# A change to a kernel

A Trainium2 kernel in raw Bass. Each change is traced through the code before it is run; then its result is given, and at the end why.

## The kernel

This version passes the check below. Parts that the changes do not touch are left out, as marked.

~~~python
import concourse.bass as bass
from concourse import mybir
from contextlib import ExitStack
class Step:
    def __init__(self, i, c, unroll, total):
        if isinstance(i, int):
            i, c = 0, i * unroll + c
        self.i, self.c, self.unroll, self.total = i, c, unroll, total
        self.peeled = isinstance(i, int)
    def live(self, lag=0):
        return not self.peeled or 0 <= self.c - lag < self.total
    def has(self, lag):
# ... lines 13 to 19 left out
def alone(eng, passed):
    eng.sem_inc(passed, 1)
def run_steps(eng, body, unroll, total, first, last_lag, ahead):
    begin = -(-first // unroll)
# ... lines 24 to 31 left out
def load_group(eng, by_src, er, rq, nxt, s, k, TB, T, done, indices):
    P, C, Q = er.shape[0], er.shape[3], er.shape[0] // TB
    start, n = k * TB * P, min(TB, T - k * TB)
    rows = by_src[start:start + n * P, :].rearrange("(t p) w -> p t w", p=P)
    eng.dma_start(er[:, s, 0:n, :], rows[:, :, 0:C]).then_inc(indices, 16)
    for t in range(n):
        tile = by_src[start + t * P:start + (t + 1) * P, :].rearrange("(q r) w -> r q w", r=Q)
        eng.dma_start(rq[t * Q:(t + 1) * Q, s, :, :], tile).then_inc(done, 16)
    eng.dma_start(nxt[:, s, 0:n], by_src[start + 1:start + n * P + 1, 0:1].rearrange("(t p) w -> p (t w)", p=P),
# ... lines 41 to 45 left out
def gnn_kernel(nc, x, src, dst, attr3, attr32, attr5, w_rs, w_rp, w_rd, w_pp, w_pd,
# ... lines 47 to 51 left out
    P = 128
    N, F = x.shape
# ... lines 54 to 56 left out
    TB = 4
    BLOCK = TB * P
    NB = -(-N // BLOCK)
    ND = 8
    FILL = 4
    NA = NB - ND
# ... lines 63 to 69 stand in the diff
    assert CHUNKS * CH == T
# ... lines 71 to 76 stand in the diff
    C_RBF = C_D + ND5
    W = C_RBF + NRBF
    Q = P // TB
    assert NRBF == Q and C_RBF <= Q
    SRC_ROWS = T * P + 1
    SIDES = 2
    SPARE = 1 + TB + SIDES
    PAD = N
    LOW = 256
    HIGH = PAD // LOW + 1
    xb_view = lambda row, dram: dram[row, :].rearrange("(p t) f -> p t f", t=TB)
    ctx = ExitStack()
    with ctx:
# ... lines 90 to 93 left out
        by_low = nc.dram_tensor("edges_by_low", [P * T, W], fp32, kind="Internal").ap()
        by_src = nc.dram_tensor("edges_by_src", [SRC_ROWS, W], fp32, kind="Internal").ap()
        htab = nc.dram_tensor("node_h", [N, F], fp32, kind="Internal").ap()
        ysum = nc.dram_tensor("node_sums", [N + SPARE * P, F], fp32, kind="Internal").ap()
# ... lines 98 to 100 left out
        ones_h = sb("ones_h", [P, P], bf16)
        digits_h = sb("digits_h", [P, LOW], bf16)
        column = sb("column", [P, LOW])
# ... lines 104 to 120 left out
        quad = ctx.enter_context(nc.psum_tensor("quad", [P, TB, 512], fp32))
        psum = [quad[:, j, :] for j in range(TB)] + [ctx.enter_context(nc.psum_tensor(f"bank{i}", [P, 512], fp32))[:, :] for i in range(TB, 8)]
# ... lines 123 to 135 left out
        def rows_there(k):
            each = 16 * (TB + 2)
            short = 16 * (TB - (T - k * TB)) if k == G - 1 and T - k * TB < TB else 0
            return each * (k // U + 1) - (0 if k % U else 16) - short
# ... lines 140 to 143 left out
        pay = psb("pay", [P, T, W])
        st_src = psb("st_src", [P, T], i32)
        st_dst = psb("st_dst", [P, T], i32)
        st3 = psb("st3", [P, T, NP3])
        st5 = psb("st5", [P, T, ND5])
        st32 = psb("st32", [P, T, NRBF])
        digit_i = psb("digit_i", [P, T], i32)
        digit_f = psb("digit_f", [P, T])
        onehot = psb("onehot", [P, T, LOW], bf16)
        counts_h = psb("counts_h", [P, LOW], bf16)
        total = psb("total", [P, LOW])
        base = psb("base", [P, LOW])
        picked = psb("picked", [P, CH, LOW], bf16)
        rank_f = psb("rank_f", [P, T])
        rank_i = psb("rank_i", [P, T], i32)
        equal = psb("equal", [P, CHUNKS, CH, CH])
        earlier = psb("earlier", [P, CH, CH])
        corr = psb("corr", [P, T])
# ... lines 162 to 169 left out
        at = P * T
        left = max(SRC_ROWS - at, 0)
        while left:
            each = 3 if left >= 3 else 1
            parts = min(P, left // each)
            groups.append((at, parts, each))
            at += parts * each
            left -= parts * each
        def load_parts(dram, tile, eng, s, per):
            n = 0
            cut = FULL_P // 16 * 16
            flat = dram.rearrange("e c -> (e c)") if len(dram.shape) == 2 else dram
            for lo, hi, size in ((0, cut, T), (cut, FULL_P, T), (FULL_P, FULL_P + 1, REST)):
                if hi > lo and size:
                    first = lo * T * per
                    eng.dma_start(tile[lo:hi, 0:size * per],
                                  flat[first:first + (hi - lo) * size * per].rearrange("(p c) -> p c", p=hi - lo)).then_inc(s, 16)
                    n += 1
            return n
# ... lines 189 to 196 stand in the diff
                    if self.chunks + 5 * c // 2 + lag == k:
                        return c
                return None
        def at(b):
            return slice(N - BLOCK, N) if b == NB - 1 else slice(b * BLOCK, (b + 1) * BLOCK)
        def first_stage():
# ... lines 203 to 213 stand in the diff
            st_done, ln_done, xc_done, nrm_v, nrm_a = (sem("n_" + s) for s in (
                "stats_done", "norm_steps_done", "centred", "rectified_by_vector", "rectified_by_scalar"))
            xT_done, s1_done, a_done, s2_done, b_done, s3_done, o_done, row_done = (sem("n_" + s) for s in (
                "xT_done", "s1_done", "a_done", "s2_done", "b_done", "s3_done", "o_done", "row_done"))
            s_w, s_w2, s_cst, s_staged, s_src, s_edges, s_pay, s_init, s_dve = (sem(s) for s in (
                "weights_in", "edge_weights_in", "constants_made", "stages_cleared", "src_in", "edges_in",
                "payload_made", "tables_initialised", "constants_derived"))
            s_back = [sem(f"sorted_by_low_in{i}") for i in range(len(PIECES))]
            s_corr, s_oh, s_count, s_counts, s_total, s_base, s_run, s_pick, s_rank = (sem(s) for s in (
                "corrections_made", "onehots_made", "counts_done", "counts_read", "totals_done",
                "bases_made", "running_counts", "ranks_picked", "rank_indices_made"))
            s_scat = [sem(f"scattered{i}") for i in range(CH)]
            s_digit, s_equal = sem("digit_steps"), sem("equal_steps")
            s_scan = sem("scan_steps")
# ... lines 228 to 235 stand in the diff
                    blocks = []
                elif k == moved + 1:
                    blocks = list(range(blocks[0] - 1, blocks[-1] + 1))
# ... lines 239 to 248 stand in the diff
                return TB if any(ps.alone[0] <= k <= ps.alone[1] for ps in passes) else TB // 2
            def by_vector(n):
# ... lines 251 to 263 stand in the diff
                eng.wait_ge(nrm_v, by_vector(NB))
                eng.wait_ge(nrm_a, NB)
            ring_x_in = [(x_in[s], 16 * len(range(s, NB, NX))) for s in range(4 + ND, 8 + ND)]
            ring_stored = [(h_stored[s], 16 * len(range(s, NB, 4))) for s in range(4)]
            late_x_in = [(x_in[s], 16 * len(range(s, NB, NX))) for s in range(4, 4 + ND)]
            def kept_rows(d):
                return xin[:, 4 + d, :, :].rearrange("p t f -> p (t f)")
            def sync(sp):
                def load_x(b):
                    s = b % NX
                    if b >= NX:
                        if by_vector(b - NX + 1):
                            sp.wait_ge(nrm_v, by_vector(b - NX + 1))
                        sp.wait_ge(nrm_a, b - NX + 1)
                    sp.dma_start(xin[:, s, :, :], xb_view(at(b), x)).then_inc(x_in[s], 16)
                def store(b):
                    s = b % 4
                    sp.wait_ge(row_done, b + 1)
                    if b == NB - 1:
                        sp.wait_ge(stored[(b - 1) % 4], 16 * ((b - 1) // 4 + 1))
                    sp.dma_start(xb_view(at(b), ysum), rowout[:, s, :, :]).then_inc(stored[s], 16)
                def store_h(b):
# ... lines 286 to 288 left out
                        sp.wait_ge(nrm_v, by_vector(b + 1))
                    if b == NB - 1:
                        sp.wait_ge(h_stored[(b - 1) % 4], 16 * ((b - 1) // 4 + 1))
                    sp.dma_start(xb_view(at(b), htab), xn[:, s, :, :]).then_inc(h_stored[s], 16)
                load_x(0)
# ... lines 294 to 305 stand in the diff
                    load_x(b)
                sp.wait_ge(s_staged, 2)
                n_rest = 0
                for dram, tile, per in ((dst, st_dst, 1), (attr3, st3, NP3), (attr5, st5, ND5), (attr32, st32, NRBF)):
                    flat = tile[:, :] if per == 1 else tile[:, :, :].rearrange("p t c -> p (t c)")
                    n_rest += load_parts(dram, flat, sp, s_edges, per)
                assert n_rest == N_REST
                for b in range(8, NX):
                    load_x(b)
                store_h(0)
                store_h(1)
                for k in range(2, NB + 4):
# ... lines 318 to 324 stand in the diff
                        sp.dma_start(wpp_sb[:, :], w_pp).then_inc(s_w2, 16)
                        sp.dma_start(wpd_sb[:, :], w_pd).then_inc(s_w2, 16)
                        for j in range(TB):
                            for n, w in enumerate((w_rp, w_rd, w_rs)):
                                sp.dma_start(wr_sb[j * Q:j * Q + NRBF, n, :], w).then_inc(s_w2, 16)
                    if k == 10:
                        for row, parts, each in groups:
                            sp.dma_start(by_src[row:row + parts * each, :].rearrange("(p t) w -> p t w", t=each),
                                         padrow[0:parts, 0:each, :]).then_inc(s_init, 16)
# ... lines 334 to 344 left out
                    if NX <= k + NX - 2 < NB:
                        load_x(k + NX - 2)
                for s in s_scat:
                    sp.wait_ge(s, 2 * 16 * CHUNKS)
                sp.wait_ge(s_init, 16 * (-(-SPARE // TB) + len(groups) + ND))
                with nc.allow_non_contiguous_dma(reason="one word of each row"):
                    for g in (0, 1):
                        load_group(sp, by_src, er, rq, nxt, g, g, TB, T, rows_in[g], rows_in[g] if g else first_index_in)
            def gpsimd(pool):
# ... lines 354 to 359 left out
                def scatter(ps, c):
                    pool.wait_ge(s_rank, ps.n * CHUNKS + c + 1)
                    for j in range(CH):
                        t = c * CH + j
                        keep_pace(ps, t)
# ... lines 365 to 390 stand in the diff
                nc.gpsimd.tensor_copy(pay[:, :, C_D:C_RBF], st5[:, :, :])
                nc.gpsimd.tensor_copy(pay[:, :, C_RBF:W], st32[:, :, :]).then_inc(s_pay, 1)
                pool.wait_ge(s_pay, 1)
                for c in range(CHUNKS):
                    scatter(passes[0], c)
                for s in s_scat:
                    pool.wait_ge(s, 16 * CHUNKS)
                for i, (lo, hi) in enumerate(PIECES):
                    nc.gpsimd.dma_start(pay[:, lo:hi, :], by_low.rearrange("(p t) w -> p t w", t=T)[:, lo:hi, :]).then_inc(s_back[i], 16)
# ... lines 400 to 402 left out
                for c in range(CHUNKS):
                    scatter(passes[1], c)
                for s in s_scat:
                    pool.wait_ge(s, 2 * 16 * CHUNKS)
                for b in range(NB - 4, NB):
# ... lines 408 to 411 left out
            def vector(dve):
                def stats(b, lo, hi):
                    s = b % NX
                    if lo == 0:
                        dve.wait_ge(x_in[s], 16 * (b // NX + 1))
                    for j in range(lo, hi):
                        last = nc.vector.bn_stats(stat[:, b % 32, j, :], xin[:, s, j, :])
                    if hi == TB:
                        last.then_inc(st_done, 1)
                def norm_step(B, i):
                    b, n = batches[B]
                    q, w, at0 = B % 2, n * TB, B * LN_OPS
# ... lines 424 to 433 left out
                    elif i == 2:
                        V_.tensor_tensor(t[0], st[:, :, 1], st[:, :, 4], ALU.add).then_inc(ln_done, 1)
                    elif i == 3:
                        V_.tensor_tensor(t[2], st[:, :, 2], st[:, :, 5], ALU.add).then_inc(ln_done, 1)
                    elif i == 4:
                        V_.tensor_tensor(t[1], t[1], t[1], ALU.mult).then_inc(ln_done, 1)
                    elif i == 5:
                        V_.tensor_scalar(mean, t[0], 0.5, None, ALU.mult).then_inc(ln_done, 1)
                    elif i == 6:
                        V_.scalar_tensor_tensor(out=t[1], in0=t[1], scalar=F / 4.0, in1=t[2], op0=ALU.mult, op1=ALU.add).then_inc(ln_done, 1)
                    elif i == 7:
                        V_.tensor_scalar(t[2], t[1], 1.0 / F, EPS, ALU.mult, ALU.add).then_inc(ln_done, 1)
                    elif i == 8:
                        V_.tensor_scalar(t[3], t[1], -0.5 / F, -0.5 * EPS, ALU.mult, ALU.add).then_inc(ln_done, 1)
                    elif i == 9:
                        V_.tensor_single_scalar(t[4].bitcast(i32), t[2].bitcast(i32), 1, op=ALU.arith_shift_right).then_inc(ln_done, 1)
                    elif i == 10:
                        V_.tensor_scalar(t[5].bitcast(i32), t[4].bitcast(i32), -1.0, float(0x5f3759df), ALU.mult, ALU.add).then_inc(ln_done, 1)
                    elif i in (11, 14, 17):
                        V_.tensor_tensor(t[0], t[5], t[5], ALU.mult).then_inc(ln_done, 1)
                    elif i in (12, 15, 18):
                        V_.tensor_tensor(t[0], t[0], t[3], ALU.mult).then_inc(ln_done, 1)
                    elif i in (13, 16):
                        V_.scalar_tensor_tensor(out=t[5], in0=t[0], scalar=1.5, in1=t[5], op0=ALU.add, op1=ALU.mult).then_inc(ln_done, 1)
                    elif i == 19:
                        if B >= 2:
                            last = batches[B - 2][0] + batches[B - 2][1]
# ... lines 461 to 463 left out
                        V_.scalar_tensor_tensor(out=r, in0=t[0], scalar=1.5, in1=t[5], op0=ALU.add, op1=ALU.mult).then_inc(ln_done, 1)
                    elif i == 20:
                        V_.scalar_tensor_tensor(out=nb, in0=mean, scalar=-1.0, in1=r, op0=ALU.mult, op1=ALU.mult).then_inc(ln_done, 1)
                def centre(b):
                    if b < NB and by_scalar(b) < TB:
                        B = batch_of(b)
                        q, i, s, d = B % 2, (b - batches[B][0]) * TB, b % NX, TB - by_scalar(b)
                        dve.wait_ge(ln_done, (B + 1) * LN_OPS)
# ... lines 472 to 474 left out
                        nc.vector.tensor_tensor(xn[:, b % 4, 0:d, :], xin[:, s, 0:d, :],
                                                means[:, q, i:i + d].unsqueeze(2).to_broadcast([P, d, F]), ALU.subtract).then_inc(xc_done, 1)
                def rectify(b):
                    if b < NB and by_scalar(b) < TB:
                        B = batch_of(b)
                        q, i, d = B % 2, (b - batches[B][0]) * TB, TB - by_scalar(b)
                        dve.wait_ge(xc_done, by_vector(b + 1))
                        nc.vector.scalar_tensor_tensor(out=xn[:, b % 4, 0:d, :], in0=xn[:, b % 4, 0:d, :], scalar=0.0,
                                                       in1=rnorm[:, q, i:i + d].unsqueeze(2).to_broadcast([P, d, F]),
                                                       op0=ALU.max, op1=ALU.mult).then_inc(nrm_v, 1)
                def digits(ps, i):
                    lo, hi = PIECES[i] if ps.n else (0, T)
                    steps = 2 + 3 * i if ps.n else 0
                    if ps.n == 0:
                        dve.wait_ge(s_src, 16 * N_SRC)
                        nc.vector.tensor_single_scalar(digit_i[:, :], st_src[:, :], LOW - 1, op=ALU.bitwise_and).then_inc(s_digit, 1)
                    else:
                        dve.wait_ge(s_back[i], 16)
                        nc.vector.tensor_copy(digit_i[:, lo:hi], pay[:, lo:hi, 0]).then_inc(s_digit, 1)
                        dve.wait_ge(s_digit, steps + 1)
                        steps += 1
                        nc.vector.tensor_single_scalar(digit_i[:, lo:hi], digit_i[:, lo:hi], LOW.bit_length() - 1,
                                                       op=ALU.arith_shift_right).then_inc(s_digit, 1)
                    dve.wait_ge(s_digit, steps + 1)
# ... lines 499 to 513 stand in the diff
                        for t in range(OH * g, OH * (g + 1)):
                            for i, (lo, hi) in enumerate(PIECES):
# ... lines 516 to 522 stand in the diff
                    dve.wait_ge(s_total, ps.n + 1)
                    w = ps.width
                    nc.vector.tensor_copy(total[:, 0:w], BANK_COUNT[:, 0:w]).then_inc(s_scan, 1)
                    dve.wait_ge(s_scan, ps.n + 1)
                    nc.vector.tensor_tensor_scan(base[:, 1:w], total[:, 0:w - 1], zeros[:, 0:w - 1], 0.0, ALU.add, ALU.add).then_inc(s_base, 1)
                def picks(ps, c, tiles, between):
                    n = ps.n
                    dve.wait_ge(s_run, n * CHUNKS + c + 1)
                    for j in tiles:
                        t = c * CH + j
                        nc.vector.scalar_tensor_tensor(
                            out=picked[:, j, 0:ps.width], in0=BANK_RUN[:, 0:ps.width], scalar=1.0, in1=onehot[:, t, 0:ps.width],
                            op0=ALU.mult, op1=ALU.mult, accum_out=rank_f[:, t:t + 1]).then_inc(s_pick, 1)
                        between()
                def ranks(ps, c, tiles):
                    n = ps.n
                    if CH - 1 in tiles:
                        cols = slice(c * CH, (c + 1) * CH)
                        dve.wait_ge(s_pick, (n * CHUNKS + c + 1) * CH)
                        dve.wait_ge(s_corr, n + 1)
                        nc.vector.scalar_tensor_tensor(out=rank_i[:, cols], in0=rank_f[:, cols], scalar=0.0, in1=corr[:, cols],
                                                       op0=ALU.add, op1=ALU.add).then_inc(s_rank, 1)
                n_chain = [0]
                def link(ins):
                    n_chain[0] += 1
                    ins.then_inc(s_dve, 1)
                    dve.wait_ge(s_dve, n_chain[0])
                dve.wait_ge(s_cst, 1)
                link(nc.vector.tensor_scalar(ident[:, :], column[:, 0:P], part[:, 0:1], None, ALU.is_equal))
                nc.vector.tensor_copy(digits_h[:, :], column[:, :])
                nc.vector.tensor_scalar(ident_h[:, :], column[:, 0:P], part[:, 0:1], None, ALU.is_equal)
# ... lines 554 to 562 stand in the diff
                        if todo:
                            norm_step(*todo.pop(0))
                    centre(k + 1)
# ... lines 566 to 572 stand in the diff
                    if not blocks:
                        rectify(k + 1)
                    if pick:
                        picks(*pick, next_norm_step)
# ... lines 577 to 583 stand in the diff
                    if pick:
# ... lines 585 to 591 stand in the diff
                            totals(ps)
                    if k == 9:
                        for j in range(TB):
                            nc.vector.tensor_scalar(trash_by_tile[:, j:j + 1], part[:, :], float(N + (1 + j) * P), None, ALU.add)
                        for j in range(SIDES):
                            nc.vector.tensor_scalar(trash_by_side[:, j:j + 1], part[:, :], float(N + (1 + TB + j) * P), None, ALU.add)
                        nc.vector.tensor_copy(row_i4[:, :], part[:, :]).then_inc(s_dve, 1)
                    if k == 10:
                        dve.wait_ge(s_dve, 3)
                        nc.vector.tensor_single_scalar(row_i4[:, :], row_i4[:, :], Q - 1, op=ALU.bitwise_and).then_inc(s_dve, 1)
                        dve.wait_ge(s_dve, 4)
                        nc.vector.tensor_copy(row_4[:, :], row_i4[:, :]).then_inc(s_dve, 1)
                    if k == 11:
                        dve.wait_ge(s_dve, 5)
                        nc.vector.tensor_scalar(p_rows[:, :], row_4[:, :], float(C_D), None, ALU.is_lt)
                        nc.vector.tensor_scalar(below[:, :], row_4[:, :], float(C_RBF), None, ALU.is_lt).then_inc(s_dve, 1)
                    if k == 12:
                        dve.wait_ge(s_dve, 6)
                        nc.vector.tensor_scalar(d_rows[:, :], row_4[:, :], float(C_D), below[:, 0:1], ALU.is_ge, ALU.mult)
                        nc.vector.scalar_tensor_tensor(out=p_rows[:, :], in0=row_4[:, :], scalar=float(C_P), in1=p_rows[:, :],
                                                       op0=ALU.is_ge, op1=ALU.mult).then_inc(s_dve, 1)
            def scalar(act):
                def norm(b, j):
                    if b < NB and TB - by_scalar(b) <= j < TB:
                        B = batch_of(b)
                        q, i, s = B % 2, (b - batches[B][0]) * TB + j, b % NX
                        act.wait_ge(ln_done, (B + 1) * LN_OPS)
                        if b >= 4:
                            act.wait_ge(xT_done, min(b - 3, NK))
                            if j == TB - by_scalar(b):
                                act.wait_ge(h_stored[b % 4], 16 * (b // 4))
                        ins = nc.scalar.activation(xn[:, b % 4, j, :], xin[:, s, j, :], ACT.Relu,
# ... lines 624 to 630 stand in the diff
                for k in range(NB + 3):
                    if k < NK:
                        act.wait_ge(xT_done, k + 1)
                        if k >= 3:
                            act.wait_ge(a_done, k - 2)
                        nc.scalar.activation(s1[:, k % 3, :], BANK_X[k % 4][:, :], ACT.Silu).then_inc(s1_done, 1)
# ... lines 637 to 647 left out
                    if 0 <= k - 2 < NK:
                        act.wait_ge(b_done, k - 1)
                        if k - 2 >= NA:
                            act.wait_ge(nrm_v, by_vector(NB - NB % NX + 4 + FILL))
                        elif k >= 5:
# ... lines 653 to 661 left out
            def tensor(pe):
                start = dict(stop=True, skip_group_check=True)
                def counts(ps, k, place):
                    for g, where in enumerate(ps.counted_at):
                        if where == (k, place):
                            pe.wait_ge(s_oh, ps.n * (T // OH) + g + 1)
                            for t in range(OH * g, OH * (g + 1)):
                                last = nc.tensor.matmul(BANK_COUNT[:, 0:ps.width], ident_h[:, :], onehot[:, t, 0:ps.width], start=t == 0, **start)
                            if g == T // OH - 1:
                                last.then_inc(s_count, 1)
                def seeds(ps):
                    pe.wait_ge(s_counts, ps.n + 1)
                    nc.tensor.matmul(BANK_COUNT[:, 0:ps.width], ones_h[:, :], counts_h[:, 0:ps.width], start=True, **start).then_inc(s_total, 1)
                    nc.tensor.matmul(BANK_RUN[:, 0:ps.width], before_h[:, :], counts_h[:, 0:ps.width], start=True, **start)
                def running(ps, c):
                    pe.wait_ge(s_pick, (ps.n * CHUNKS + c) * CH)
                    for t in range((c - 1) * CH, c * CH):
                        last = nc.tensor.matmul(BANK_RUN[:, 0:ps.width], ident_h[:, :], onehot[:, t, 0:ps.width], start=False, **start)
                    last.then_inc(s_run, 1)
                pe.wait_ge(s_dve, 1)
                for k in range(NK + 2):
# ... lines 683 to 692 left out
                    for ps in passes:
                        if k == ps.chunks:
                            pe.wait_ge(s_base, ps.n + 1)
                            nc.tensor.matmul(BANK_RUN[:, 0:ps.width], ident[:, :], base[:, 0:ps.width], start=False, **start).then_inc(s_run, 1)
                        elif ps.chunk(k):
# ... lines 698 to 705 left out
                    if k == 1:
                        pe.wait_ge(s_dve, 2)
                    for ps in passes:
# ... lines 709 to 713 left out
                    for ps in passes:
                        if k == ps.seeded_at:
# ... lines 716 to 724 left out
                    for ps in passes:
                        counts(ps, k, 1)
            def made(eng):
                eng.wait_ge(s_w2, 16 * (5 + 3 * TB))
                eng.wait_ge(s_dve, 7)
# ... lines 730 to 734 left out
        def rows_of(k):
            def at(lag):
                if k.peeled and k.c - lag == NB - 1:
# ... lines 738 to 743 left out
        def final_stored(eng, stored, before):
            for b in range(NB - 4, NB):
                eng.wait_ge(stored[b % 4], before[b % 4] + 16 * (b // 4 + 1))
        def final_stage(edges_added, late_done, late_s3_of, ring_x_in, ring_stored):
# ... lines 748 to 765 left out
            def squares(k, lag=0):
                upto = k.c - lag
                if k.peeled:
                    return sum(c % 4 in SQUARE for c in range(min(upto + 1, NA)))
                return (k.i + upto // 4) * len(SQUARE) + sum(s <= upto % 4 for s in SQUARE)
            def others(k, lag=0):
                upto = k.c - lag
                if k.peeled:
                    return upto + 1 - squares(k, lag)
                return (k.i + upto // 4) * (4 - len(SQUARE)) + sum(s not in SQUARE for s in range(upto % 4 + 1))
# ... lines 776 to 782 left out
            def steps(eng, body):
                run_steps(eng, body, 4, NB, LAG + 4, LAG, AHEAD)
            def sync(sp):
                def load_x(k, lag):
                    if k.live(lag):
                        s = k.slot(lag)
                        if k.has(lag + 4):
                            sp.wait_ge(row_done, k.n(lag + 3))
                            alone(sp, passed)
                        sp.dma_start(xin[:, s, :, :], xb_view(rows_of(k)(lag), x)).then_inc(x_in[s], 16)
                def load_y(k, lag):
                    if k.live(lag):
                        s = k.slot(lag)
                        if k.has(lag + 4):
# ... lines 797 to 800 left out
                            alone(sp, passed)
# ... lines 802 to 820 left out
            def vector(dve):
# ... lines 822 to 828 left out
                def residual(k, lag):
                    if k.live(lag) and in_squares(k, lag):
# ... lines 831 to 833 left out
                        nc.vector.scalar_tensor_tensor(out=square_of(s), in0=BANK_X[s][:, :], scalar=b2_sb[:, m:m + 1], in1=square_of(s),
                                                       op0=ALU.add, op1=ALU.add).then_inc(h_done, 1)
                def body(k):
# ... lines 837 to 839 left out
                    if k.live(3):
# ... lines 841 to 845 left out
                        nc.vector.tensor_tensor(rowout[:, q, :, :].rearrange("p t f -> p (t f)"), BANK_O[:, :],
                                                xin[:, q, :, :].rearrange("p t f -> p (t f)"), ALU.add).then_inc(row_done, 1)
# ... lines 848 to 937 left out
        with nc.Block() as block:
            @block.sync
            def _(sp):
# ... lines 941 to 943 left out
            def _(pool):
# ... lines 945 to 947 left out
            def _(dve):
# ... lines 949 to 951 left out
            def _(act):
# ... lines 953 to 955 left out
            def _(pe):
                for stage in (node, edges, final):
                    stage[4](pe)
def edge_phase(nc, env):
# ... lines 960 to 963 left out
    P, F, TB, G, T, W, Q, NRBF, BLOCK = (env[n] for n in ("P", "F", "TB", "G", "T", "W", "Q", "NRBF", "BLOCK"))
    C_P, C_D, C_RBF, NP3, ND5 = (env[n] for n in ("C_P", "C_D", "C_RBF", "NP3", "ND5"))
    htab, by_src, ysum, psum, quad, sb = (env[n] for n in ("htab", "by_src", "ysum", "psum", "quad", "sb"))
# ... lines 967 to 974 left out
    xin, xb_view, at, NA, ND, FILL, h_made, late_x_in = (
        env[n] for n in ("xin", "xb_view", "at", "NA", "ND", "FILL", "h_made", "late_x_in"))
# ... lines 977 to 990 left out
    same = sb("same", [P, TB, P])
# ... lines 992 to 1057 left out
    def sync(sp):
# ... lines 1059 to 1087 left out
        def load_src_row(k):
            if k < G:
# ... lines 1090 to 1093 left out
                sp.dma_start(srow[:, s, 0:e], src_row[0:1, k * BLOCK:k * BLOCK + e].to_broadcast([P, e])).then_inc(srow_in[s], 16)
# ... lines 1095 to 1136 left out
    def gpsimd(pool):
# ... lines 1138 to 1147 left out
        def add_rows(t):
            if 0 <= t < G:
                pool.wait_ge(u_done, t + 1)
                pool.wait_ge(row_done, t + 1)
                for j in range(tiles(t)):
                    if t >= 1:
                        pool.wait_ge(added[j], 16 * t)
                    nc.gpsimd.indirect_dma_start(
                        out=ysum, out_offset=bass.IndirectOffsetOnAxis(ap=row_i[:, t % 2, j:j + 1], axis=0),
                        in_=urow[:, t % 2, j, :], in_offset=None, compute_op=ALU.add).then_inc(added[j], 16)
# ... lines 1158 to 1163 left out
        for n, side in enumerate((1, 0)):
            pool.wait_ge(item_done, n + 1)
            nc.gpsimd.indirect_dma_start(
                out=ysum, out_offset=bass.IndirectOffsetOnAxis(ap=item_row[0:NT, side:side + 1], axis=0),
                in_=item_out[0:NT, side, :], in_offset=None, compute_op=ALU.add).then_inc(item_added, 16)
    def vector(dve):
# ... lines 1170 to 1193 left out
        def residual(k, m):
            if k < G:
# ... lines 1196 to 1199 left out
                nc.vector.scalar_tensor_tensor(out=h2[:, m, 0:e], in0=BANK_B[:, 0:e], scalar=b2_sb[:, MLP[m]:MLP[m] + 1],
                                               in1=hT[:, k % 2, 0:e], op0=ALU.add, op1=ALU.add).then_inc(h2_done, 1)
        def message(k, m):
            if k < G:
# ... lines 1204 to 1213 left out
                nc.vector.tensor_tensor(dest[:, 0:e], BANK_O[:, 0:e], gate[:, m, 0:e], ALU.mult).then_inc(msg_done, 1)
        def masks(t):
            if 0 <= t < G:
# ... lines 1217 to 1223 left out
                nc.vector.tensor_tensor(same[:, 0:n, :], srow[:, t % 2, 0:n * P].rearrange("p (t e) -> p t e", t=n),
                                        src.unsqueeze(2).to_broadcast([P, n, P]), ALU.is_equal).then_inc(same_done, 1)
                dve.wait_ge(seg_ps, t + 1)
                dve.wait_ge(same_done, t + 1)
                nc.vector.tensor_tensor(gram[:, 0:n, :, :], quad[:, 0:n, 0:2 * P].rearrange("p t (a e) -> p t a e", a=2),
                                        same[:, 0:n, :].unsqueeze(2).to_broadcast([P, n, 2, P]), ALU.mult).then_inc(gram_done, 1)
                nc.vector.tensor_copy(first_last[:, 0:n, 0], same[:, 0:n, 0])
                nc.vector.tensor_tensor(first_last[:, 0:n, 1], same[:, 0:n, P - 1], same[:, 0:n, 0], ALU.is_gt).then_inc(fl_done, 1)
# ... lines 1232 to 1234 left out
                nc.vector.tensor_tensor(bw[:, 0:n, :, :], er[:, s, 0:n, C_P:C_RBF].unsqueeze(3).to_broadcast([P, n, NC, SIDES]),
                                        first_last[:, 0:n, :].unsqueeze(2).to_broadcast([P, n, NC, SIDES]), ALU.mult).then_inc(bw_done, 1)
                nc.vector.tensor_tensor(edge[:, 0:n], first_last[:, 0:n, 0], first_last[:, 0:n, 1], ALU.add).then_inc(idx, 1)
        def rows(t):
            if 0 <= t < G:
# ... lines 1240 to 1246 left out
                nc.vector.tensor_tensor(row_f[:, 0:n], row_f[:, 0:n], keep[:, 0:n], ALU.mult).then_inc(idx, 1)
                dve.wait_ge(idx, 4 * t + 4)
                nc.vector.tensor_tensor(row_i[:, t % 2, 0:n], row_f[:, 0:n], trash_by_tile[:, 0:n], ALU.add).then_inc(row_done, 1)
        def products(t, j):
            if 0 <= t < G and j < tiles(t):
# ... lines 1252 to 1254 left out
                nc.vector.tensor_tensor(prod[:, j, :, :], BANK_T[j % 2][:, 0:2 * F].rearrange("p (a f) -> p a f", a=2),
                                        AB[:, j, :, :].rearrange("p (a b) f -> p a b f", b=2)[:, :, 0, :], ALU.mult).then_inc(prod_done, 1)
        def sums(t):
            if 0 <= t < G:
# ... lines 1259 to 1262 left out
                nc.vector.tensor_tensor(allsum[:, 0, 0:n, :], prod[:, 0:n, 0, :], prod[:, 0:n, 1, :], ALU.add).then_inc(part_done, 1)
                dve.wait_ge(part_done, t + 1)
                dve.wait_ge(msg_done, 3 * t + 3)
                nc.vector.tensor_tensor(allsum[:, 1, 0:n, :], allsum[:, 0, 0:n, :], msg[:, t % 2, 0:n, :], ALU.add).then_inc(sum_done, 1)
        def key_masks():
# ... lines 1268 to 1274 left out
            nc.vector.tensor_tensor(item_one[0:NT, :], keys[0:NT, 0:1], keys[0:NT, 1:2], ALU.is_equal).then_inc(key_done, 1)
# ... lines 1276 to 1279 left out
            nc.vector.tensor_tensor(item_f[0:NT, :], item_f[0:NT, :], item_ends[0:NT, :], ALU.mult).then_inc(key_done, 1)
            dve.wait_ge(key_done, 7)
            nc.vector.tensor_tensor(item_row[0:NT, :], item_f[0:NT, :], trash_by_side[0:NT, :], ALU.add).then_inc(item_rows, 1)
# ... lines 1283 to 1287 left out
        def own_last_segments():
# ... lines 1289 to 1297 left out
            nc.vector.tensor_tensor(item_out[0:NT, 1, :], prods[:, 0, :], items_s[0:NT, 1, :], ALU.add).then_inc(item_done, 1)
        def joined_segments():
# ... lines 1300 to 1308 left out
            nc.vector.tensor_tensor(item_out[0:NT, 0, :], prods[:, 0, :], BANK_AB[0:NT, 0:F], ALU.add).then_inc(item_done, 1)
# ... lines 1310 to 1441 left out
    def tensor(pe):
# ... lines 1443 to 1555 left out
        def key_rows():
            pe.wait_ge(keys_in, 48)
            nc.tensor.transpose(BANK_O[0:NT, 0:NT], keys[0:NT, 0:1].to_broadcast([NT, NT]), ident[0:NT, 0:NT]).then_inc(key_ps, 1)
        def border_totals():
# ... lines 1560 to 1563 left out
            pe.wait_ge(prod_done, T)
# ... lines 1565 to 1668 left out
~~~

## The check

Each version is built for the chip and then run in the instruction-level simulator with its race detector on. The run must end, and the outputs must be finite and agree with the reference within bounds. A version can fail by a data race, a semaphore race, a deadlock, NaN or inf, wrong values, a read of memory that it has not written, or a refusal by the build. The simulator fills memory that was never written with NaN and refuses most reads of bytes that still belong to an earlier tile.

## Change 1, to the kernel above

~~~diff
--- before.py
+++ after.py
@@ -63,7 +63,7 @@
     NK = NA + FILL
     NX = 20
     CH = 7
-    OH = 14
+    OH = 7
     PIECES = ((0, 28), (28, 56), (56, 98))
     T = -(-E // P)
     CHUNKS = T // CH
@@ -71,6 +71,7 @@
     FULL_P = E // T
     assert T <= 256 and T % OH == 0 and PIECES[-1][1] == T
     REST = E - FULL_P * T
+    assert FULL_P == P - 1 and REST
     G = -(-T // TB)
     C_P = 2
     C_D = C_P + NP3
@@ -189,8 +190,9 @@
         N_SRC = 3
         N_REST = 12
         class Pass:
-            def __init__(self, n, made_at, counted_at, seeded_at, chunks, alone, dram, width):
+            def __init__(self, n, made_at, counted_at, seeded_at, picked_at, chunks, alone, dram, width):
                 self.n, self.made_at, self.counted_at, self.seeded_at = n, made_at, counted_at, seeded_at
+                self.picked_at = picked_at
                 self.chunks, self.scatters, self.alone, self.dram, self.width = chunks, chunks, alone, dram, width
             def chunk(self, k, lag=0):
                 for c in range(CHUNKS):
@@ -203,11 +205,13 @@
             m = 0
             BANK_X = (psum[0], psum[1], psum[2], psum[6])
             BANK_A, BANK_COUNT, BANK_RUN, BANK_O = psum[3], psum[4], psum[5], psum[7]
-            passes = (Pass(0, {0: (0, 3), 1: (3, 7)}, ((1, 0), (1, 0), (1, 0), (2, 0), (2, 0), (2, 0), (2, 0)), 2, 4, (0, 2), by_low, LOW),
-                      Pass(1, {48: (0, 7)}, ((49, 0), (49, 1), (50, 0), (50, 1), (51, 0), (51, 1), (52, 0)), 52, 53, (48, 53), by_src, HIGH))
+            places = ((1, 0), (1, 1), (2, 0), (2, 1), (2, 1), (3, 0), (3, 1), (3, 1), (3, 1), (4, 0), (4, 0), (4, 0), (4, 0), (4, 0))
+            again = tuple(p for p in ((50, 0), (50, 1), (51, 0), (51, 1), (52, 0), (52, 1), (53, 0)) for _ in range(2))
+            passes = (Pass(0, {0: (0, 14)}, places, 4, 3, 5, (0, 5), by_low, LOW),
+                      Pass(1, {49: (0, 14)}, again, 53, 54, 54, (49, 54), by_src, HIGH))
             LN_OPS = 20
             LARGE = 32
-            batches = [(0, 2), (2, 2)] + [(b, 4) for b in range(4, LARGE, 4)] + [(b, min(8, NB - b)) for b in range(LARGE, NB, 8)]
+            batches = [(b, 4) for b in range(0, LARGE, 4)] + [(b, min(8, NB - b)) for b in range(LARGE, NB, 8)]
             x_in = [sem(f"n_x_in{i}") for i in range(NX)]
             stored = [sem(f"n_stored{i}") for i in range(4)]
             h_stored = [sem(f"h_stored{i}") for i in range(4)]
@@ -228,8 +232,8 @@
             def batch_of(b):
                 return next(i for i, (s, n) in enumerate(batches) if s <= b < s + n)
             def stats_at(k):
-                early = ((2, 3), (4, 5, 6, 7), (8, 9), (10, 11), (12, 13), (14,), (15,))
-                upto = [k + 9 + min(max(k - 7, 0) // 2, 5) for k in (k - 1, k)]
+                early = ((4, 5, 6, 7), (8, 9), (10,), (11,), (), (12,), (13, 14), (15,))
+                upto = [k + 8 + min(max(k - 8, 0) // 2, 6) for k in (k - 1, k)]
                 blocks = list(early[k] if k < len(early) else range(upto[0] + 1, upto[1] + 1))
                 moved = min(passes[1].made_at)
                 if k == moved:
@@ -239,10 +243,16 @@
                 return [b for b in blocks if b < NB]
             def norm_steps_at(k):
                 for B, (b, n) in enumerate(batches):
-                    first, steps = ((0, 1), (0, 1), (1, 1), (3, 3))[B] if B < 4 else (b - 5, 4) if b <= LARGE else (b - 6, 5)
-                    if B and first <= k < first + steps:
+                    if B == 1:
+                        todo = {0: range(1, LN_OPS + 1)}
+                    elif B == 2:
+                        todo = {3: range(1, CH + 1), 4: range(CH + 1, LN_OPS + 1)}
+                    else:
+                        first, steps = (b - 5, 4) if b <= LARGE else (b - 6, 5)
                         each = -(-LN_OPS // steps)
-                        return [(B, i) for i in range(1, LN_OPS + 1) if (i - 1) // each == k - first]
+                        todo = {first + n: range(1 + each * n, 1 + min(each * (n + 1), LN_OPS)) for n in range(steps)}
+                    if B and k in todo:
+                        return [(B, i) for i in todo[k]]
                 return []
             def by_scalar(b):
                 k = max(b - 1, 0)
@@ -251,13 +261,17 @@
                 return sum(by_scalar(b) < TB for b in range(n))
             def picks_at(k):
                 for ps in passes:
-                    if k == ps.chunks:
+                    if k == ps.picked_at:
                         return ps, 0, range(CH)
                     for half in (0, 1):
                         c = ps.chunk(k, half)
                         if c:
                             return ps, c, ((0, 1, 2, 3), (4, 5, 6))[half]
                 return None
+            def same_digits(n):
+                d = digit_f[:, :].rearrange("p (c j) -> p c j", j=CH)
+                nc.vector.tensor_tensor(equal[:, :, :, :], d.unsqueeze(3).to_broadcast([P, CHUNKS, CH, CH]),
+                                        d.unsqueeze(2).to_broadcast([P, CHUNKS, CH, CH]), ALU.is_equal).then_inc(s_equal, 1)
             def h_made(eng):
                 for b in range(NB - 4, NB):
                     eng.wait_ge(h_stored[b % 4], 16 * (b // 4 + 1))
@@ -294,12 +308,12 @@
                 load_x(1)
                 sp.wait_ge(s_staged, 1)
                 assert load_parts(src, st_src[:, :], sp, s_src, 1) == N_SRC
+                load_x(2)
+                load_x(3)
                 sp.dma_start(w1_sb[:, m, :], w1[m, :, :]).then_inc(s_w, 16)
                 with nc.allow_non_contiguous_dma(reason="biases to partitions"):
                     sp.dma_start(b1_sb[:, :], b1.rearrange("m k -> k m"), allow_slow_non_contiguous=True).then_inc(s_w, 16)
                     sp.dma_start(b2_sb[:, :], b2.rearrange("m k -> k m"), allow_slow_non_contiguous=True).then_inc(s_w, 16)
-                load_x(2)
-                load_x(3)
                 sp.dma_start(w2_sb[:, m, :], w2[m, :, :]).then_inc(s_w, 16)
                 sp.dma_start(wo_sb[:, m, :], wout[m, :, :]).then_inc(s_w, 16)
                 for b in range(4, 8):
@@ -318,7 +332,7 @@
                     if k < NB:
                         store_h(k)
                     if k == 6:
-                        sp.wait_ge(s_cst, 4)
+                        sp.wait_ge(s_cst, 5)
                         sp.dma_start(w1_sb[:, m + 1:, :], w1[m + 1:, :, :].rearrange("m k n -> k m n")).then_inc(s_w2, 16)
                         sp.dma_start(w2_sb[:, m + 1:, :], w2[m + 1:, :, :].rearrange("m k n -> k m n")).then_inc(s_w2, 16)
                         sp.dma_start(wo_sb[:, m + 1:, :], wout[m + 1:, :, :].rearrange("m k n -> k m n")).then_inc(s_w2, 16)
@@ -365,26 +379,38 @@
                         nc.gpsimd.indirect_dma_start(
                             out=ps.dram, out_offset=bass.IndirectOffsetOnAxis(ap=rank_i[:, t:t + 1], axis=0),
                             in_=pay[:, t, :], in_offset=None).then_inc(s_scat[j], 16)
+                nc.gpsimd.memset(st_src[:, REST:T], PAD).then_inc(s_staged, 1)
                 nc.gpsimd.iota(column[:, :], [[1, LOW]], base=0, channel_multiplier=0,
                                allow_small_or_imprecise_dtypes=True)
                 nc.gpsimd.iota(part[:, :], [[0, 1]], base=0, channel_multiplier=1,
-                               allow_small_or_imprecise_dtypes=True)
+                               allow_small_or_imprecise_dtypes=True).then_inc(s_cst, 1)
+                pool.wait_ge(s_dve, 2)
                 nc.gpsimd.memset(zeros[:, :], 0.0).then_inc(s_cst, 1)
-                nc.gpsimd.memset(st_src[:, :], PAD).then_inc(s_staged, 1)
-                nc.gpsimd.memset(st_dst[:, :], 0)
-                nc.gpsimd.memset(st3[:, :, :], 0.0)
-                nc.gpsimd.memset(st5[:, :, :], 0.0)
-                nc.gpsimd.memset(st32[:, :, :], 0.0).then_inc(s_staged, 1)
-                nc.gpsimd.memset(ones_h[:, :], 1.0)
+                nc.gpsimd.memset(st_dst[:, REST:T], 0)
+                nc.gpsimd.memset(st3[:, REST:T, :], 0.0)
+                nc.gpsimd.memset(st5[:, REST:T, :], 0.0)
+                nc.gpsimd.memset(st32[:, REST:T, :], 0.0).then_inc(s_staged, 1)
                 nc.gpsimd.memset(earlier[:, :, :], 0.0).then_inc(s_cst, 1)
-                pool.wait_ge(s_cst, 2)
+                pool.wait_ge(s_cst, 3)
                 for j in range(1, CH):
                     nc.gpsimd.memset(earlier[:, j, 0:j], 1.0)
+                nc.gpsimd.memset(ones_h[:, :], 1.0)
                 nc.gpsimd.memset(padrow[:, :, :], 0.0)
                 nc.gpsimd.memset(base[:, 0:1], 0.0).then_inc(s_cst, 1)
-                pool.wait_ge(s_cst, 3)
+                pool.wait_ge(s_cst, 4)
+                pool.wait_ge(s_equal, 1)
+                nc.gpsimd.tensor_tensor(equal[:, :, :, :], equal[:, :, :, :],
+                                        earlier[:, :, :].unsqueeze(1).to_broadcast([P, CHUNKS, CH, CH]), ALU.mult).then_inc(s_equal, 1)
+                same = equal[:, :, :, :].rearrange("p c j i -> p (c j) i")
+                pool.wait_ge(s_equal, 2)
+                nc.gpsimd.tensor_tensor(same[:, :, 0:3], same[:, :, 0:3], same[:, :, 3:6], ALU.add).then_inc(s_equal, 1)
+                pool.wait_ge(s_equal, 3)
+                nc.gpsimd.tensor_tensor(same[:, :, 0], same[:, :, 0], same[:, :, 1], ALU.add).then_inc(s_equal, 1)
+                pool.wait_ge(s_equal, 4)
+                nc.gpsimd.tensor_tensor(corr[:, :], same[:, :, 0], same[:, :, 2], ALU.add).then_inc(s_corr, 1)
                 nc.gpsimd.memset(padrow[:, :, 0:1], float(PAD)).then_inc(s_cst, 1)
                 pool.wait_ge(s_edges, 16 * N_REST)
+                pool.wait_ge(s_oh, T // OH)
                 nc.gpsimd.tensor_copy(pay[:, :, 0:1], st_src[:, :].unsqueeze(2))
                 nc.gpsimd.tensor_copy(pay[:, :, 1:2].bitcast(i32), st_dst[:, :].unsqueeze(2))
                 nc.gpsimd.tensor_copy(pay[:, :, C_P:C_D], st3[:, :, :])
@@ -499,15 +525,10 @@
                     nc.vector.tensor_copy(digit_f[:, lo:hi], digit_i[:, lo:hi]).then_inc(s_digit, 1)
                     dve.wait_ge(s_digit, steps + 2)
                 def corrections(ps):
-                    n = ps.n
-                    d = digit_f[:, :].rearrange("p (c j) -> p c j", j=CH)
-                    nc.vector.tensor_tensor(equal[:, :, :, :], d.unsqueeze(3).to_broadcast([P, CHUNKS, CH, CH]),
-                                            d.unsqueeze(2).to_broadcast([P, CHUNKS, CH, CH]), ALU.is_equal).then_inc(s_equal, 1)
-                    dve.wait_ge(s_equal, 2 * n + 1)
-                    dve.wait_ge(s_cst, 3)
+                    dve.wait_ge(s_equal, 4 + 1)
                     nc.vector.tensor_tensor(equal[:, :, :, :], equal[:, :, :, :],
                                             earlier[:, :, :].unsqueeze(1).to_broadcast([P, CHUNKS, CH, CH]), ALU.mult).then_inc(s_equal, 1)
-                    dve.wait_ge(s_equal, 2 * n + 2)
+                    dve.wait_ge(s_equal, 4 + 2)
                     nc.vector.tensor_reduce(corr[:, :], equal[:, :, :, :].rearrange("p c j i -> p (c j) i"), AX.X, ALU.add).then_inc(s_corr, 1)
                 def onehots(ps, k, between):
                     for g in range(*ps.made_at[k]):
@@ -516,7 +537,7 @@
                                 if ps.n and t == lo:
                                     digits(ps, i)
                             last = nc.vector.tensor_scalar(onehot[:, t, 0:ps.width], digits_h[:, 0:ps.width], digit_f[:, t:t + 1], None, ALU.is_equal)
-                            if t % 2:
+                            if t % 2 or ps.n == 0:
                                 between()
                         last.then_inc(s_oh, 1)
                 def totals(ps):
@@ -554,9 +575,12 @@
                 nc.vector.tensor_scalar(before_h[:, :], column[:, 0:P], part[:, 0:1], None, ALU.is_gt).then_inc(s_dve, 1)
                 for b in (0, 1):
                     stats(b, 0, TB)
+                digits(passes[0], 0)
+                same_digits(0)
+                for b in (2, 3):
+                    stats(b, 0, TB)
                 for i in range(1, LN_OPS + 1):
                     norm_step(0, i)
-                digits(passes[0], 0)
                 for k in range(NB):
                     blocks, todo, pick = stats_at(k), norm_steps_at(k), picks_at(k)
                     def next_norm_step():
@@ -566,7 +590,7 @@
                     for b in blocks:
                         for j in range(TB):
                             stats(b, j, j + 1)
-                            if k >= 7 and k != min(passes[1].made_at) + 1:
+                            if k >= 8 and k != min(passes[1].made_at) + 1:
                                 next_norm_step()
                         if b == blocks[0]:
                             rectify(k + 1)
@@ -577,7 +601,8 @@
                     for ps in passes:
                         if k in ps.made_at:
                             onehots(ps, k, next_norm_step)
-                        if k == max(ps.made_at) + (3 if ps.n else 1):
+                        if ps.n and k == max(ps.made_at) + 3:
+                            same_digits(ps.n)
                             corrections(ps)
                     while todo:
                         next_norm_step()
@@ -585,7 +610,7 @@
                         ranks(*pick)
                     for ps in passes:
                         if k == max(ps.made_at) + 1:
-                            dve.wait_ge(s_cst, 3)
+                            dve.wait_ge(s_cst, 4)
                             dve.wait_ge(s_count, ps.n + 1)
                             nc.vector.tensor_copy(counts_h[:, 0:ps.width], BANK_COUNT[:, 0:ps.width]).then_inc(s_counts, 1)
                         if k == max(ps.made_at) + 2:
@@ -624,7 +649,7 @@
                                                    bias=nbias[:, q, i:i + 1], scale=rnorm[:, q, i:i + 1])
                         if j == TB - 1:
                             ins.then_inc(nrm_a, 1)
-                act.wait_ge(s_cst, 1)
+                act.wait_ge(s_cst, 2)
                 nc.scalar.activation(warm[:, :], zeros[:, 0:1], ACT.Silu)
                 for j in range(TB):
                     norm(0, j)
~~~

### Trace

1. The hunks in order.
 - `OH = 7` sets the group size of `s_oh`.
 - An assert on `FULL_P` and `REST`.
 - `Pass` gains `picked_at`.
 - Pass 0 and pass 1 get new `made_at`, count places (BANK_COUNT), seed, chunk and `alone` numbers; `batches` starts with fours.
 - `stats_at` and `norm_steps_at` get a new schedule (`stat`, `ln_done`).
 - `picks_at` uses `picked_at`; `same_digits` writes `equal` and increments `s_equal`.
 - Sync issues blocks 2 and 3 earlier and waits `s_cst` 5.
 - Pool clears only columns `REST:T`, has a new `s_cst` order, computes pass 0's `corr` itself, and waits `s_dve` and `s_oh`.
 - `corrections` serves pass 1 only; `between()` runs at each `t` in pass 0.
 - The vector prologue and loop conditions change; scalar waits `s_cst` 2.

2. Group counts. T = 98 by the last piece, so T // OH = 14. `places` has 1+1+1+2+1+3+5 = 14 entries, `again` 7*2 = 14, and `made_at` (0, 14) covers all. Piece starts 0, 28, 56 are tile indices met by `t == lo`. The PE waits `ps.n * 14 + g + 1`, matching one `s_oh` increment per seven tiles. Closed.

3. Staging. Does a partition keep unwritten columns? `load_parts` fills partitions 0 to 111 and 112 to 126 with T columns and partition 127 with REST; the assert fixes FULL_P at 127. The memset of `REST:T` on all partitions covers the tail of 127. The loads overwrite it after `s_staged` 1 (st_src) or 2 (others), the latter increment standing on the last of the memsets. The shape of E is left out, but T = 98 gives E in 12417..12544 and only E above 12446 satisfies the new assert; this stays a small residual risk.

4. `s_cst` now steps: 1 part iota, 2 zeros, 3 earlier cleared, 4 base, 5 padrow column.
 - Vector reads `column` and `part` after 1. One Pool core finishes its share of an instruction before starting the next, so the increment on `part` covers `column`.
 - Scalar reads `zeros` after 2; the vector scan reads it after `wait_ge(s_cst, 4)` at k = 1.
 - `ones_h` precedes 4, and PE seeds wait `s_counts`, which follows that wait. Sync waits 5 before using `padrow`.
 - Pool waits `s_dve` 2, which vector reaches from `s_cst` 1 alone: no cycle.

5. Pool's correction. Are the operands legal? All are SBUF with at most three free dims, and the partition is never crossed. `equal` is [P,14,7,7]; `earlier[j, i]` is 1 for i < j <= 6, so i = 6 is always 0. Adding 3:6 into 0:3, then 1 into 0, then 2 gives the sum over i = 0..5, equal to the old reduction. Small integers in fp32 are exact. Each stage waits `s_equal` 1, 2, 3, 4 in turn, and `earlier` is complete by `s_cst` 4. Values are right.

6. Can different increments meet an `s_equal` wait? Vector gives 1, Pool 2, 3, 4. Vector's next `same_digits(1)` is at k = 52, after `ranks` at k = 3 waited `s_corr` 1, which follows Pool's last read of `equal`. It then gives 5, waits 5, gives 6, waits 6. `s_corr` 2 comes from vector after it saw 1. This closes on `dve.wait_ge(s_corr, n + 1)`. `digit_f` is rewritten at k = 49 and only vector reads it; its reads up to k = 0 are covered by vector's `s_count` 1 wait at k = 1, which follows `s_oh` 14, and `s_digit` 2 + 3i is still right.

7. Start of the vector engine. Stats 0, 1, digits, `same_digits`, stats 2, 3, then batch 0 (blocks 0..3): all stats precede the steps. k = 0: stats 4..7, then onehots with 98 calls of `between` for 20 steps of batch 1. k = 1: stats 8, 9; k = 2: 10; k = 3: 11, then seven batch-2 steps in seven picks; k = 4: 13 steps, with `blocks` empty and `rectify` taken by `if not blocks`. k = 5..7: stats 12, 13, 14, 15; batch 3 runs at 7..10 with no interleaving at 7.

8. Is a later batch ever started before its stats? `upto(8)` = 16, `upto(10)` = 19, batch 16 starts at 11. Batch 20 starts at 15, `upto(14)` = 25. Batch 32 starts at 27, `upto(26)` = 40. Batch 40 starts at 34, `upto(33)` = 47. Batch 56 starts at 50: the block-63 stats move from 49 to 50, and the condition `k != min(passes[1].made_at) + 1` stops interleaving there. Closed.

9. Deadlock in pass 0. Vector k = 1 waits `s_count` 1, emitted by PE at (4, 0). PE then needs normed blocks through about 4; with `alone` (0, 5) blocks 0..6 are wholly scalar's, and `ln_done` for 0..7 is complete at vector k = 0. Scalar's `h_stored` waits depend on sync, which waits only `s_staged` 2 and norms. PE 4 seeds wait `s_counts` 1 (vector k = 1). Vector k = 2 waits `s_total`. Vector k = 3 waits `s_run` 1 from PE k = 5, which waits `s_base` from vector k = 2. Block 8 needs batch 2, finished at vector k = 4; PE 5 has no printed need of block 8. No cycle.

10. After that, c = 1 is at 5 + 2 = 7 in both engines, `s_pick` 7 being already met. `chunk(5)` and `chunk(6, 1)` return 0, which is falsy, so chunk 0 is not picked twice. `centre(7)` and `rectify(7)` run at vector k = 6 and match `by_vector`.

11. Reused buffers. Batch 2 step 19 at k = 4 overwrites batch 0's norm factors. The printed guard takes `last` = 4 and its wait lines are left out; scalar norms 0..3 do not depend on it. `means` of batch 0 has no reader past its own step 20, since those blocks are scalar's; for batch 3 step 5 at k = 7, `centre(7)` has already run.

12. Pool waits `s_oh` 14 before the `pay` copies. Vector k = 0 supplies it, needing only x_in 4..7 and earlier constants, while sync's loads of those blocks never wait for the copies. At k = 6 sync waits `s_cst` 5, issued before Pool's `s_oh` wait and dependent on `s_equal` 1 only. No cycle.

13. Pass 1. Vector k = 50 waits PE (53, 0); blocks 50..55 are scalar's, with batch 48 finished at k = 46. Seeds at 53, chunks and picks at 54: the same offsets as before. `BANK_COUNT` is rewritten only after `s_oh` exceeds 14, after `total` was read. `BANK_RUN` seeds follow `s_counts` 2, after all pass 0 picks. Onehot rewrites follow `s_run` 14, past PE's reads. The last half chunk is 54 + 32 + 1 = 87, one later than before; N is left out, so NB above 87 is not confirmed. `keep_pace` is left out as well.

14. Weighing: no fault is found. The riskiest new access is Pool writing `corr` and `equal` while vector later reads and rewrites them; `dve.wait_ge(s_corr, n + 1)` closes it. The long vector wait at k = 1 for PE k = 4 is closed by batch 1 being finished at k = 0. What remains uncertain is in the left-out pacing and block count. The forecast is a pass.

Verdict before the run: it passes the check (chance of passing: 85 in 100).

### Result

The version passed the check. It also gave the right result on a Trainium2 chip.

## Why change 1 passed

A near version failed with a data race:

~~~text
RaceCondition: Serialization hazard (Pool instruction with Q7 core 0 writing SBUF partitions 96-111 then Pool instruction with Q7 core 6 writing SBUF partitions 96-111): the earlier instruction is Pool instruction #5 and engine Pool is only synchronized with Pool instructions through #4 when the current instruction issues; two Q7 cores both reading, or both writing, the same 16 SBUF partitions at the same time can corrupt data and hang the Pool engine (seen on trn2 hardware). Make the Pool engine wait for the earlier instruction's completion before it issues the current one.
Earlier instruction:
[cut]
~~~

From that version to this one (the hunks that bear on the fault; 2 others are left out):

~~~diff
--- before.py
+++ after.py
@@ -72,5 +72,4 @@
     assert T <= 256 and T % OH == 0 and PIECES[-1][1] == T
     REST = E - FULL_P * T
-    PADDED = P - 32
     assert FULL_P == P - 1 and REST
     G = -(-T // TB)
@@ -381,5 +380,5 @@
                             out=ps.dram, out_offset=bass.IndirectOffsetOnAxis(ap=rank_i[:, t:t + 1], axis=0),
                             in_=pay[:, t, :], in_offset=None).then_inc(s_scat[j], 16)
-                nc.gpsimd.memset(st_src[PADDED:P, REST:T], PAD).then_inc(s_staged, 1)
+                nc.gpsimd.memset(st_src[:, REST:T], PAD).then_inc(s_staged, 1)
                 nc.gpsimd.iota(column[:, :], [[1, LOW]], base=0, channel_multiplier=0,
                                allow_small_or_imprecise_dtypes=True)
@@ -388,8 +387,8 @@
                 pool.wait_ge(s_dve, 2)
                 nc.gpsimd.memset(zeros[:, :], 0.0).then_inc(s_cst, 1)
-                nc.gpsimd.memset(st_dst[PADDED:P, REST:T], 0)
-                nc.gpsimd.memset(st3[PADDED:P, REST:T, :], 0.0)
-                nc.gpsimd.memset(st5[PADDED:P, REST:T, :], 0.0)
-                nc.gpsimd.memset(st32[PADDED:P, REST:T, :], 0.0).then_inc(s_staged, 1)
+                nc.gpsimd.memset(st_dst[:, REST:T], 0)
+                nc.gpsimd.memset(st3[:, REST:T, :], 0.0)
+                nc.gpsimd.memset(st5[:, REST:T, :], 0.0)
+                nc.gpsimd.memset(st32[:, REST:T, :], 0.0).then_inc(s_staged, 1)
                 nc.gpsimd.memset(earlier[:, :, :], 0.0).then_inc(s_cst, 1)
                 pool.wait_ge(s_cst, 3)
~~~

The trimmed Pool clears could most easily have broken the map of Q7 cores. In a Pool compute instruction the cores are counted from the operand's start partition. The message gives the rule: two cores writing the same 16 partitions need a wait between the instructions.

In the near version `PADDED` was `P - 32`, so `memset(st_src[PADDED:P, REST:T], PAD)` and the four like it started at partition 96. There core 0 wrote 96-111, while a full-height Pool instruction puts core 6 on them. The message reports exactly that pair: core 0, then core 6, with Pool synchronized only through #4 when #5 mattered. It does not name the lines. The earlier one is likely one of the `PADDED:P` clears, the later one a full-height Pool write such as the `column` iota or the `earlier` clear.

This version writes `st_src[:, REST:T]`, `st_dst[:, REST:T]` and `st3`, `st5`, `st32` likewise, only the columns trimmed. Every printed Pool compute operand then starts at partition 0, so core k keeps its own 16 partitions and this hazard between different cores needs no wait. The full-height clear still precedes the loads through `s_staged`, and `assert FULL_P == P - 1 and REST` ties the cleared columns to the one short row.

Pool's new `corr` is ordered by the `s_equal` waits and `dve.wait_ge(s_corr, n + 1)`.

The trace in hindsight. The forecast was right. Steps 3, 5, 6 and 9 decided it: staging, Pool's sums, the `s_equal` order and no cycle at vector k = 1. Step 3 noted the memset is "on all partitions" but never asked which core writes which partitions, the hazard the near version met.

Step 12 is false in "dependent on `s_equal` 1 only": the `s_cst` 5 memset also follows `pool.wait_ge(s_dve, 2)` and `pool.wait_ge(s_equal, 4)`. Vector and Pool supply those without sync's k = 6, so no cycle results.

Step 7's "no interleaving at 7" holds only for the stats: `picks_at(7)` gives chunk 1, and `picks(*pick, next_norm_step)` interleaves batch 3 steps with those picks. This does no harm, since the stats of block 15 are already issued.

Steps 11 and 13 rested on left-out lines: the guard before step 19, `keep_pace`, and N. The pass settles step 3's doubt about E, since the assert held, and the doubt about NB in step 13.

To carry over. When a Pool memset is trimmed, check its start partition against its unsynchronized Pool neighbours: cutting columns keeps the core map, while starting at partition 96 puts core 0 where a full-height instruction uses core 6.
